# Rework of the kernel's output tail: the first half leaves through a VectorE block transpose and blockwise stores, and the second half is finished and copied out in smaller pieces

A Trainium2 kernel in raw Bass, reviewed for correctness before it was run.

## The reference

~~~python
import numpy as np
import jax
import jax.numpy as jnp
def _softmax(x, axis=-1):
    return jax.nn.softmax(x, axis=axis)
def _gelu(x):
    return jax.nn.gelu(x, approximate=True)
def _silu(x):
    return jax.nn.silu(x)
def _sigmoid(x):
    return jax.nn.sigmoid(x)
def _layernorm(x, axis=-1, eps=1e-05):
    m = jnp.mean(x, axis=axis, keepdims=True)
    v = jnp.var(x, axis=axis, keepdims=True)
    return (x - m) / jnp.sqrt(v + eps)
def _scatter_add(tgt, idx, src, axis=0):
    return tgt.at[idx].add(src)
def _segment_sum(src, seg, n):
    return jax.ops.segment_sum(src, seg, n)
kernel_name = 'mk_cond_resid_d1_seqx_r8_4de8da'
def setup_inputs(seed: int=0):
    np.random.seed(seed)
    _w = jnp.asarray
    def _rec_inputs():
        import jax
        import jax.numpy as jnp
        _rk = jax.random.key(seed)
        x = -0.0005207 + 1.001 * jax.random.normal(jax.random.fold_in(_rk, 1), (8, 128, 128), jnp.float32)
        _lenS = 128 - jax.random.randint(jax.random.fold_in(_rk, 7), (8,), 0, max(1, 128 // 4) + 1, jnp.int32)
        _lenS2 = 128 - jax.random.randint(jax.random.fold_in(_rk, 8), (8,), 0, max(1, 128 // 4) + 1, jnp.int32)
        fside_Bx8_0 = jax.random.uniform(jax.random.fold_in(_rk, 11), (8, 8), jnp.float32, 0.0, 0.556406)
        condB_sharedgateprob = jax.random.uniform(jax.random.fold_in(_rk, 12), (8,), jnp.float32, 0.0, 0.794948)
        return (x, fside_Bx8_0, condB_sharedgateprob)
    x, fside_Bx8_0, condB_sharedgateprob = _rec_inputs()
    def _L0_cond_setup():
        import jax, jax.numpy as jnp
        import numpy as np
        E, B, S, D, F = (8, 2, 128, 128, 512)
        key = jax.random.key(seed)
        ks = jax.random.split(key, 9)
        sc_d = 1.0 / np.sqrt(D)
        sc_f = 1.0 / np.sqrt(F)
        hidden_states = jax.random.normal(ks[0], (B, S, D), dtype=jnp.float32)
        gating_probs = jax.nn.softmax(jax.random.normal(ks[1], (B, E), dtype=jnp.float32), axis=-1)
        shared_gate_prob = jax.nn.sigmoid(jax.random.normal(ks[2], (B, 1), dtype=jnp.float32))
        Wg = jax.random.normal(ks[3], (E, D, F), dtype=jnp.float32) * sc_d
        Wu = jax.random.normal(ks[4], (E, D, F), dtype=jnp.float32) * sc_d
        Wd = jax.random.normal(ks[5], (E, F, D), dtype=jnp.float32) * sc_f
        Sg = jax.random.normal(ks[6], (D, F), dtype=jnp.float32) * sc_d
        Su = jax.random.normal(ks[7], (D, F), dtype=jnp.float32) * sc_d
        Sd = jax.random.normal(ks[8], (F, D), dtype=jnp.float32) * sc_f
        return {'hidden_states': hidden_states, 'gating_probs': gating_probs, 'shared_gate_prob': shared_gate_prob, 'Wg': Wg, 'Wu': Wu, 'Wd': Wd, 'Sg': Sg, 'Su': Su, 'Sd': Sd}
    _L0_cond_all = _L0_cond_setup()
    _L0_cond_in = {k: v for k, v in _L0_cond_all.items() if k in ('Wg', 'Wu', 'Wd', 'Sg', 'Su', 'Sd')}
    del _L0_cond_all
    return {'x': x, 'fside_Bx8_0': fside_Bx8_0, 'condB_sharedgateprob': condB_sharedgateprob, 'L0_cond_Wg': _L0_cond_in['Wg'], 'L0_cond_Wu': _L0_cond_in['Wu'], 'L0_cond_Wd': _L0_cond_in['Wd'], 'L0_cond_Sg': _L0_cond_in['Sg'], 'L0_cond_Su': _L0_cond_in['Su'], 'L0_cond_Sd': _L0_cond_in['Sd']}
def reference(x, fside_Bx8_0, condB_sharedgateprob, L0_cond_Wg, L0_cond_Wu, L0_cond_Wd, L0_cond_Sg, L0_cond_Su, L0_cond_Sd):
    import jax
    import jax.numpy as jnp
    def _L0_cond_ref(hidden_states, gating_probs, shared_gate_prob, Wg, Wu, Wd, Sg, Su, Sd):
        import jax, jax.numpy as jnp
        import numpy as np
        E, B, S, D, F = (8, 2, 128, 128, 512)
        h = hidden_states
        g = jnp.einsum('bsd,edf->ebsf', h, Wg)
        u = jnp.einsum('bsd,edf->ebsf', h, Wu)
        expert_outs = jnp.einsum('ebsf,efd->ebsd', jax.nn.silu(g) * u, Wd)
        expert_output = jnp.einsum('be,ebsd->bsd', gating_probs, expert_outs)
        shared = jnp.einsum('bsf,fd->bsd', jax.nn.silu(h @ Sg) * (h @ Su), Sd)
        sg = shared_gate_prob[:, :, None]
        return (1.0 - sg) * expert_output + sg * shared
    x = x + _L0_cond_ref(x, fside_Bx8_0, condB_sharedgateprob[:, None], L0_cond_Wg, L0_cond_Wu, L0_cond_Wd, L0_cond_Sg, L0_cond_Su, L0_cond_Sd)
    return x
_drawn_inputs = setup_inputs
def setup_inputs(seed=0):
    import zlib
    import numpy as np
    out = dict(_drawn_inputs(seed))
    spreads = {}
    factors = {}
    for name, (base, spread) in spreads.items():
        noise = np.random.default_rng([zlib.crc32(name.encode()), seed]).standard_normal(out[name].shape)
        drawn = base * np.exp(spread * noise) if base else spread * noise
        out[name] = jnp.asarray(drawn.astype(out[name].dtype))
    for name, factor in factors.items():
        out[name] = (out[name] * factor).astype(out[name].dtype)
    return out
~~~

## The kernel before

This version passed the check below.

~~~python
from contextlib import ExitStack
import concourse.bass as bass
from concourse import mybir
FP32 = mybir.dt.float32
FP32R = mybir.dt.float32r
BF16 = mybir.dt.bfloat16
ALU = mybir.AluOpType
ACT = mybir.ActivationFunctionType
P = 128
HALVES = 2
LAG = 2
BANKS = 2
HB = 4
GATE, UP, DOWN = range(3)
DMA = 16
WARM_UP = 6
WARM_BETWEEN = 2
def build(nc, x, gates, shared_gate, Wg, Wu, Wd, Sg, Su, Sd, out):
    B, S, D = x.shape
    E, _, F = Wg.shape
    assert S == P and D == P and F % P == 0
    NF = F // P
    UNITS = NF * HALVES
    HBATCH = B // HALVES
    N = HBATCH * S
    NQ = N // P
    PER = P // HBATCH
    HALF_N = N // 2
    HALF_Q = NQ // 2
    MID = (E - 2) // 2
    LAST = (E + 1) * UNITS - 1
    PREPARE = [("slice", 0), ("half", 0)] + [("slice", n) for n in range(1, NF)] + [("half", 1)]
    assert E % 2 == 0 and NF == 4 and UNITS % HB == 0 and UNITS % BANKS == 0 and NQ == 4
    assert LAG == BANKS and HB > LAG and UNITS == LAG + len(PREPARE)
    ctx = ExitStack()
    with ctx:
        def sbuf(name, shape, dtype):
            return ctx.enter_context(nc.sbuf_tensor(name, shape, dtype))
        def sem(name):
            return ctx.enter_context(nc.semaphore(name))
        x_nat = sbuf("x_nat", [P, HALVES, NQ, D], FP32)
        x_t = sbuf("x_t", [P, HALVES, N], FP32)
        x_hi = sbuf("x_hi", [P, HALVES, N], FP32R)
        x_lo = sbuf("x_lo", [P, HALVES, N], FP32R)
        xs = sbuf("xs", [P, HALVES, N], FP32)
        xs_hi = [sbuf(f"xs_hi{i}", [P, HALVES, N], FP32R) for i in range(2)]
        xs_lo = [sbuf(f"xs_lo{i}", [P, HALVES, N], FP32R) for i in range(2)]
        w_raw = [sbuf(f"w_raw{i}", [P, 3, NF, P], FP32) for i in range(2)]
        w_hi = [sbuf(f"w_hi{i}", [P, 3, NF, P], FP32R) for i in range(2)]
        w_lo = [sbuf(f"w_lo{i}", [P, 3, NF, P], FP32R) for i in range(2)]
        silu = [sbuf(f"silu{i}", [P, N], FP32) for i in range(BANKS)]
        h_hi = [sbuf(f"h_hi{i}", [P, N], FP32R) for i in range(HB)]
        h_lo = [sbuf(f"h_lo{i}", [P, N], FP32R) for i in range(HB)]
        h_last = sbuf("h_last", [P, N], FP32)
        gates_sb = sbuf("gates_sb", [P, B, E], FP32)
        sg_sb = sbuf("sg_sb", [P, B], FP32)
        not_sg = sbuf("not_sg", [P, B], FP32)
        coef = sbuf("coef", [P, E, B], FP32)
        ident = sbuf("ident", [P, P], FP32)
        zeros = sbuf("zeros", [P, N], BF16)
        table = sbuf("table", [P, 1], FP32)
        base_t = sbuf("base_t", [P, HALVES, N], FP32)
        y_t = sbuf("y_t", [P, HALVES, N], FP32)
        out_sb = sbuf("out_sb", [P, HALVES, NQ, D], FP32)
        def banks(name, n):
            return [ctx.enter_context(nc.psum_tensor(f"{name}{i}", [P, N], FP32)) for i in range(n)]
        y_ps = banks("y_ps", HALVES)
        g_ps = banks("g_ps", BANKS)
        u_ps = banks("u_ps", BANKS)
        h_ps = banks("h_ps", BANKS)
        first_ps = [y_ps[0], h_ps[0]]
        nat_ps = [g_ps[1], u_ps[0]]
        x_loaded = [sem(f"x_loaded{h}") for h in range(HALVES)]
        sg_loaded = sem("sg_loaded")
        gates_loaded = sem("gates_loaded")
        first_w_loaded = [sem(f"first_w_loaded{k}") for k in range(3)]
        w_loaded = [sem(f"w_loaded{i}") for i in range(2)]
        zeros_set = sem("zeros_set")
        ident_zeroed = sem("ident_zeroed")
        ident_built = sem("ident_built")
        one_minus = sem("one_minus")
        coef_ready = sem("coef_ready")
        x_transposed = sem("x_transposed")
        x_hi_done = sem("x_hi_done")
        x_lo_done = sem("x_lo_done")
        x_t_done = sem("x_t_done")
        first_act_hi = sem("first_act_hi")
        first_dve_hi = sem("first_dve_hi")
        first_dve_lo = sem("first_dve_lo")
        first_pool_lo = sem("first_pool_lo")
        base_scaled = sem("base_scaled")
        base_done = sem("base_done")
        xs_done = sem("xs_done")
        xs_hi_done = sem("xs_hi_done")
        xs_lo_done = sem("xs_lo_done")
        w_hi_done = sem("w_hi_done")
        w_lo_done = sem("w_lo_done")
        gate_done = sem("gate_done")
        up_done = sem("up_done")
        silu_done = sem("silu_done")
        hidden_done = sem("hidden_done")
        h_hi_done = sem("h_hi_done")
        h_lo_done = sem("h_lo_done")
        down_done = sem("down_done")
        y0_ready = sem("y0_ready")
        y0_transposed = sem("y0_transposed")
        first_half_ready = sem("first_half_ready")
        y1_ready = sem("y1_ready")
        nat_done = sem("nat_done")
        nat_copied = [sem(f"nat_copied{p}") for p in range(2)]
        out_stored = [sem(f"out_stored{k}") for k in range(3)]
        x_view = x.rearrange("b s d -> (b s) d").rearrange("(h p q) d -> h p q d", h=HALVES, q=NQ)
        out_view = out.rearrange("b s d -> (b s) d").rearrange("(h p q) d -> h p q d", h=HALVES, q=NQ)
        def in_slices(w):
            return w.rearrange("d (n j) -> d n j", j=P)
        def in_rows(w):
            return w.rearrange("(n p) d -> p n d", p=P)
        def f32(t):
            return t.bitcast(FP32)
        def tokens(t):
            return t.rearrange("p (q b r) -> p q b r", q=NQ, b=HBATCH)
        def by_batch(c):
            return c.unsqueeze(1).unsqueeze(3).to_broadcast([P, NQ, HBATCH, PER])
        block = ctx.enter_context(nc.Block())
        @block.sync
        def _(sp):
            sp.dma_start(w_raw[0][:, GATE, :, :], in_slices(Sg)).then_inc(first_w_loaded[GATE], DMA)
            sp.dma_start(w_raw[0][:, UP, :, :], in_slices(Su)).then_inc(first_w_loaded[UP], DMA)
            sp.dma_start(x_nat[:, 1, :, :], x_view[1]).then_inc(x_loaded[1], DMA)
            sp.dma_start(w_raw[0][:, DOWN, :, :], in_rows(Sd)).then_inc(first_w_loaded[DOWN], DMA)
            def load_expert(r, buf):
                sp.dma_start(w_raw[buf][:, GATE, :, :], in_slices(Wg[r])).then_inc(w_loaded[buf], DMA)
                sp.dma_start(w_raw[buf][:, UP, :, :], in_slices(Wu[r])).then_inc(w_loaded[buf], DMA)
                sp.dma_start(w_raw[buf][:, DOWN, :, :], in_rows(Wd[r])).then_inc(w_loaded[buf], DMA)
            load_expert(0, 1)
            sp.wait_ge(first_act_hi, 2)
            sp.wait_ge(first_dve_hi, 3)
            sp.wait_ge(first_dve_lo, 1)
            sp.wait_ge(first_pool_lo, 5)
            load_expert(1, 0)
            with sp.Fori(0, E // 2 - 1) as i:
                sp.wait_ge(w_lo_done, 2 * NF * i + NF)
                load_expert(2 * i + 2, 1)
                sp.wait_ge(w_lo_done, 2 * NF * i + 2 * NF)
                load_expert(2 * i + 3, 0)
            sp.wait_ge(first_half_ready, 1)
            sp.dma_start(out_view[0], out_sb[:, 0, :, :]).then_inc(out_stored[0], DMA)
            sp.wait_ge(nat_copied[0], 1)
            sp.dma_start(out_view[1][:, 0:HALF_Q, :], out_sb[:, 1, 0:HALF_Q, :]).then_inc(out_stored[1], DMA)
            sp.wait_ge(out_stored[0], DMA)
            sp.wait_ge(out_stored[1], DMA)
            sp.wait_ge(out_stored[2], DMA)
        @block.gpsimd
        def _(pool):
            pool.memset(ident[:, :], 0.0).then_inc(ident_zeroed, 1)
            pool.wait_ge(ident_zeroed, 1)
            pool.affine_select(out=ident[:, :], in_=ident[:, :], compare_op=ALU.not_equal, fill=1.0,
                               base=0, pattern=[[-1, P]], channel_multiplier=1).then_inc(ident_built, 1)
            pool.dma_start(sg_sb[:, :], shared_gate.partition_broadcast(P)).then_inc(sg_loaded, DMA)
            pool.dma_start(gates_sb[:, :, :], gates.partition_broadcast(P)).then_inc(gates_loaded, DMA)
            def first_lo(k, n, m):
                pool.tensor_tensor(w_lo[0][:, k, n:m, :], w_raw[0][:, k, n:m, :],
                                   f32(w_hi[0][:, k, n:m, :]), ALU.subtract).then_inc(first_pool_lo, 1)
            pool.wait_ge(first_act_hi, 1)
            first_lo(GATE, 2, 4)
            pool.wait_ge(first_act_hi, 2)
            first_lo(UP, 0, 2)
            pool.wait_ge(first_dve_hi, 2)
            first_lo(UP, 2, 4)
            pool.wait_ge(first_dve_hi, 3)
            first_lo(DOWN, 0, 1)
            first_lo(DOWN, 1, 4)
            def whole_tokens(h):
                pool.wait_ge(x_hi_done, h + 2)
                pool.wait_ge(x_lo_done, h + 2)
                pool.tensor_tensor(x_t[:, h, :], f32(x_hi[:, h, :]), f32(x_lo[:, h, :]), ALU.add)\
                    .then_inc(x_t_done, 1)
            def prepare(e, buf, halves_before, slices_before, first=False):
                for h in range(HALVES):
                    if first:
                        whole_tokens(h)
                        pool.wait_ge(x_t_done, h + 1)
                    else:
                        pool.wait_ge(xs_hi_done, halves_before - HALVES + h + 1)
                        pool.wait_ge(xs_lo_done, halves_before - HALVES + h + 1)
                    c = coef[:, e - 1, h * HBATCH:(h + 1) * HBATCH]
                    pool.tensor_tensor(tokens(xs[:, h, :]), tokens(x_t[:, h, :]), by_batch(c), ALU.mult)\
                        .then_inc(xs_done, 1)
                def slice_lo(n):
                    pool.wait_ge(w_hi_done, slices_before + n + 1)
                    pool.tensor_tensor(w_lo[buf][:, :, n, :], w_raw[buf][:, :, n, :],
                                       f32(w_hi[buf][:, :, n, :]), ALU.subtract).then_inc(w_lo_done, 1)
                def half_lo(h):
                    pool.wait_ge(xs_hi_done, halves_before + h + 1)
                    pool.tensor_tensor(xs_lo[buf][:, h, :], xs[:, h, :], f32(xs_hi[buf][:, h, :]),
                                       ALU.subtract).then_inc(xs_lo_done, 1)
                for kind, n in PREPARE:
                    (slice_lo if kind == "slice" else half_lo)(n)
            pool.wait_ge(coef_ready, 1)
            prepare(1, 1, 0, 0, first=True)
            with pool.Fori(0, E // 2 - 1) as i:
                for q in range(2):
                    prepare(2 * i + 2 + q, q, 2 * HALVES * i + HALVES * (q + 1),
                            2 * NF * i + NF * (q + 1))
            prepare(E, 0, HALVES * (E - 1), NF * (E - 1))
            for h in range(HALVES):
                pool.wait_ge(base_scaled, h + 1)
                pool.tensor_tensor(base_t[:, h, :], base_t[:, h, :], x_t[:, h, :], ALU.add)\
                    .then_inc(base_done, 1)
        @block.scalar
        def _(act):
            act.dma_start(x_nat[:, 0, :, :], x_view[0]).then_inc(x_loaded[0], DMA)
            act.wait_ge(zeros_set, 1)
            act.activation(table[:, :], zeros[:, 0:1], ACT.Silu)
            def first_hi(k, n, m):
                act.wait_ge(first_w_loaded[k], DMA)
                act.activation(w_hi[0][:, k, n:m, :], w_raw[0][:, k, n:m, :], ACT.Copy)\
                   .then_inc(first_act_hi, 1)
            for i in range(2):
                act.wait_ge(x_transposed, i + 1)
                act.activation(x_hi[:, 0, i * HALF_N:(i + 1) * HALF_N], first_ps[i][:, 0:HALF_N], ACT.Copy)\
                   .then_inc(x_hi_done, 1)
            first_hi(GATE, 2, 4)
            first_hi(UP, 0, 2)
            def second_x_hi():
                act.wait_ge(x_transposed, 3)
                act.activation(x_hi[:, 1, :], y_ps[1][:, :], ACT.Copy).then_inc(x_hi_done, 1)
            def xs_hi_half(h, buf, halves_before):
                act.wait_ge(xs_done, halves_before + h + 1)
                act.activation(xs_hi[buf][:, h, :], xs[:, h, :], ACT.Copy).then_inc(xs_hi_done, 1)
            def w_hi_slice(n, buf, loads):
                act.wait_ge(w_loaded[buf], 3 * DMA * loads)
                act.activation(w_hi[buf][:, :, n, :], w_raw[buf][:, :, n, :], ACT.Copy)\
                   .then_inc(w_hi_done, 1)
            def silu_of(n, k):
                act.wait_ge(gate_done, n + 1)
                act.activation(silu[k % BANKS][:, :], g_ps[k % BANKS][:, :], ACT.Silu)\
                   .then_inc(silu_done, 1)
            def hidden_hi(n, k):
                act.wait_ge(hidden_done, n + 1)
                act.activation(h_hi[k % HB][:, :], h_ps[k % BANKS][:, :], ACT.Copy)\
                   .then_inc(h_hi_done, 1)
            def split_next(k, buf, halves_before, loads):
                kind, n = PREPARE[k - LAG]
                if kind == "slice":
                    w_hi_slice(n, buf, loads)
                else:
                    xs_hi_half(n, buf, halves_before)
            def routed_units(base, nxt):
                for k in range(UNITS):
                    silu_of(base + k, k)
                    if nxt is not None and k == LAG:
                        act.wait_ge(down_done, base)
                    if nxt is not None and k >= LAG:
                        split_next(k, *nxt)
                    if nxt is not None or k < UNITS - 1:
                        hidden_hi(base + k, k)
            for k in range(BANKS):
                silu_of(k, k)
            hidden_hi(0, 0)
            second_x_hi()
            hidden_hi(1, 1)
            for k in range(BANKS, UNITS):
                silu_of(k, k)
                split_next(k, 1, 0, 1)
                hidden_hi(k, k)
            with act.Fori(0, E // 2 - 1) as i:
                base = 2 * UNITS * i + UNITS
                routed_units(base, (0, 2 * HALVES * i + HALVES, i + 1))
                routed_units(base + UNITS, (1, 2 * HALVES * i + 2 * HALVES, i + 2))
            routed_units((E - 1) * UNITS, (0, (E - 1) * HALVES, E // 2))
            routed_units(E * UNITS, None)
            act.wait_ge(y0_transposed, 1)
            act.activation(out_sb[:, 0, :, :], g_ps[0][:, :].rearrange("p (q d) -> p q d", q=NQ), ACT.Copy)\
               .then_inc(first_half_ready, 1)
            act.wait_ge(nat_done, 1)
            act.activation(out_sb[:, 1, 0:HALF_Q, :],
                           nat_ps[0][:, 0:HALF_N].rearrange("p (q d) -> p q d", q=HALF_Q), ACT.Copy)\
               .then_inc(nat_copied[0], 1)
            act.wait_ge(nat_copied[1], 1)
            act.dma_start(out_view[1][:, HALF_Q:NQ, :], out_sb[:, 1, HALF_Q:NQ, :]).then_inc(out_stored[2], DMA)
        @block.vector
        def _(dve):
            dve.memset(zeros[:, :], 0.0).then_inc(zeros_set, 1)
            def first_hi(k, n, m):
                dve.tensor_copy(w_hi[0][:, k, n:m, :], w_raw[0][:, k, n:m, :]).then_inc(first_dve_hi, 1)
            dve.wait_ge(first_w_loaded[GATE], DMA)
            first_hi(GATE, 0, 2)
            dve.wait_ge(first_dve_hi, 1)
            dve.tensor_tensor(w_lo[0][:, GATE, 0:2, :], w_raw[0][:, GATE, 0:2, :],
                              f32(w_hi[0][:, GATE, 0:2, :]), ALU.subtract).then_inc(first_dve_lo, 1)
            for i in range(2):
                cols = slice(i * HALF_N, (i + 1) * HALF_N)
                dve.wait_ge(x_hi_done, i + 1)
                dve.tensor_tensor(x_lo[:, 0, cols], first_ps[i][:, 0:HALF_N], f32(x_hi[:, 0, cols]),
                                  ALU.subtract).then_inc(x_lo_done, 1)
            dve.wait_ge(first_w_loaded[UP], DMA)
            first_hi(UP, 2, 4)
            dve.wait_ge(first_w_loaded[DOWN], DMA)
            first_hi(DOWN, 0, 4)
            def hidden(n, k, first=False, to=None):
                dve.wait_ge(silu_done, n + 1)
                dve.wait_ge(up_done, n + 1)
                if not first:
                    dve.wait_ge(h_lo_done, n - BANKS + 1)
                dve.tensor_tensor((to or h_ps[k % BANKS])[:, :], silu[k % BANKS][:, :], u_ps[k % BANKS][:, :],
                                  ALU.mult).then_inc(hidden_done, 1)
            def hidden_lo(n, k):
                dve.wait_ge(h_hi_done, n + 1)
                dve.tensor_tensor(h_lo[k % HB][:, :], h_ps[k % BANKS][:, :], f32(h_hi[k % HB][:, :]),
                                  ALU.subtract).then_inc(h_lo_done, 1)
            def scale_base(h):
                dve.wait_ge(down_done, NF * (h + 1))
                c = sg_sb[:, h * HBATCH:(h + 1) * HBATCH]
                dve.tensor_tensor(tokens(base_t[:, h, :]), tokens(y_ps[h][:, :]), by_batch(c), ALU.mult)\
                   .then_inc(base_scaled, 1)
            hidden(0, 0, first=True)
            hidden(1, 1, first=True)
            hidden_lo(0, 0)
            dve.wait_ge(x_hi_done, 3)
            dve.tensor_tensor(x_lo[:, 1, :], y_ps[1][:, :], f32(x_hi[:, 1, :]), ALU.subtract)\
               .then_inc(x_lo_done, 1)
            dve.wait_ge(sg_loaded, DMA)
            dve.tensor_scalar(not_sg[:, :], sg_sb[:, :], -1.0, 1.0, ALU.mult, ALU.add)\
               .then_inc(one_minus, 1)
            dve.wait_ge(gates_loaded, DMA)
            dve.wait_ge(one_minus, 1)
            dve.tensor_tensor(coef[:, :, :].rearrange("p e b -> p b e"), gates_sb[:, :, :],
                              not_sg[:, :].unsqueeze(2).to_broadcast([P, B, E]), ALU.mult)\
               .then_inc(coef_ready, 1)
            for k in range(2, UNITS):
                hidden(k, k)
                hidden_lo(k - 1, k - 1)
            for k in range(UNITS):
                hidden(UNITS + k, k)
                hidden_lo(UNITS + k - 1, (k - 1) % UNITS)
                if k == 0:
                    scale_base(0)
                if k == 3:
                    scale_base(1)
            with dve.Fori(2, E) as e:
                for k in range(UNITS):
                    hidden(UNITS * e + k, k)
                    hidden_lo(UNITS * e + k - 1, (k - 1) % UNITS)
            for k in range(UNITS - 1):
                hidden(UNITS * E + k, k)
                hidden_lo(UNITS * E + k - 1, (k - 1) % UNITS)
                if k == UNITS - 2:
                    dve.wait_ge(down_done, LAST + 1 - NF)
                    dve.wait_ge(base_done, 1)
                    dve.tensor_tensor(y_t[:, 0, :], y_ps[0][:, :], base_t[:, 0, :], ALU.add)\
                       .then_inc(y0_ready, 1)
            hidden_lo(LAST - 1, UNITS - 2)
            hidden(LAST, UNITS - 1, to=h_last)
            dve.wait_ge(down_done, LAST)
            dve.wait_ge(base_done, 2)
            for i in range(2):
                cols = slice(i * HALF_N, (i + 1) * HALF_N)
                dve.tensor_tensor(y_t[:, 1, cols], y_ps[1][:, cols], base_t[:, 1, cols], ALU.add)\
                   .then_inc(y1_ready, 1)
            dve.wait_ge(nat_done, 2)
            dve.tensor_copy(out_sb[:, 1, HALF_Q:NQ, :],
                            nat_ps[1][:, 0:HALF_N].rearrange("p (q d) -> p q d", q=HALF_Q))\
               .then_inc(nat_copied[1], 1)
        @block.tensor
        def _(pe):
            def warm(n):
                for _ in range(n):
                    pe.matmul(u_ps[1][:, :], zeros[:, 0:P], zeros[:, :], start=True, stop=True)
            pe.wait_ge(zeros_set, 1)
            warm(WARM_UP)
            pe.wait_ge(ident_built, 1)
            def down(n, k, buf, begin=False):
                f, h = k % NF, k // NF
                hi, lo = w_hi[buf][:, DOWN, f, :], w_lo[buf][:, DOWN, f, :]
                pe.wait_ge(h_hi_done, n + 1)
                pe.matmul(y_ps[h][:, :], lo, h_hi[k % HB][:, :], start=begin, stop=False,
                          skip_group_check=True)
                pe.matmul(y_ps[h][:, :], hi, h_hi[k % HB][:, :], start=False, stop=False,
                          skip_group_check=True)
                pe.wait_ge(h_lo_done, n + 1)
                pe.matmul(y_ps[h][:, :], hi, h_lo[k % HB][:, :], start=False,
                          stop=f == NF - 1, skip_group_check=True)\
                  .then_inc(down_done, 1)
            pe.wait_ge(x_loaded[0], DMA)
            for i in range(2):
                for q in range(HALF_Q):
                    last = pe.transpose(first_ps[i][:, q * P:(q + 1) * P], x_nat[:, 0, i * HALF_Q + q, :],
                                        ident[:, :])
                last.then_inc(x_transposed, 1)
            warm(WARM_BETWEEN)
            pe.wait_ge(first_dve_hi, 1)
            for i in range(2):
                cols = slice(i * HALF_N, (i + 1) * HALF_N)
                pe.wait_ge(x_hi_done, i + 1)
                for f in range(BANKS):
                    pe.matmul(g_ps[f][:, cols], w_hi[0][:, GATE, f, :], x_hi[:, 0, cols], start=i == 0,
                              stop=False, skip_group_check=True)
            pe.wait_ge(first_dve_lo, 1)
            for f in range(BANKS):
                pe.matmul(g_ps[f][:, :], w_lo[0][:, GATE, f, :], x_hi[:, 0, :], start=False, stop=False,
                          skip_group_check=True)
            pe.wait_ge(x_lo_done, 2)
            for f in range(BANKS):
                pe.matmul(g_ps[f][:, :], w_hi[0][:, GATE, f, :], x_lo[:, 0, :], start=False, stop=True,
                          skip_group_check=True).then_inc(gate_done, 1)
            pe.wait_ge(first_act_hi, 2)
            for f in range(BANKS):
                pe.matmul(u_ps[f][:, :], w_hi[0][:, UP, f, :], x_hi[:, 0, :], start=True, stop=False,
                          skip_group_check=True)
            for f in range(BANKS):
                pe.matmul(u_ps[f][:, :], w_hi[0][:, UP, f, :], x_lo[:, 0, :], start=False, stop=False,
                          skip_group_check=True)
            pe.wait_ge(first_pool_lo, 2)
            for f in range(BANKS):
                pe.matmul(u_ps[f][:, :], w_lo[0][:, UP, f, :], x_hi[:, 0, :], start=False, stop=True,
                          skip_group_check=True).then_inc(up_done, 1)
            pe.wait_ge(x_loaded[1], DMA)
            for q in range(NQ):
                last = pe.transpose(y_ps[1][:, q * P:(q + 1) * P], x_nat[:, 1, q, :], ident[:, :])
            last.then_inc(x_transposed, 1)
            for k in range(BANKS, UNITS):
                f, h = k % NF, k // NF
                g, u = g_ps[k % BANKS], u_ps[k % BANKS]
                if k == NF:
                    pe.wait_ge(x_hi_done, 3)
                    pe.wait_ge(x_lo_done, 3)
                pe.wait_ge(silu_done, k - BANKS + 1)
                pe.wait_ge(first_act_hi, 1)
                pe.matmul(g[:, :], w_hi[0][:, GATE, f, :], x_hi[:, h, :], start=True, stop=False)
                pe.matmul(g[:, :], w_hi[0][:, GATE, f, :], x_lo[:, h, :], start=False, stop=False)
                pe.wait_ge(first_pool_lo, 1)
                pe.matmul(g[:, :], w_lo[0][:, GATE, f, :], x_hi[:, h, :], start=False, stop=True)\
                  .then_inc(gate_done, 1)
                pe.wait_ge(hidden_done, k - BANKS + 1)
                pe.wait_ge(first_dve_hi, 2)
                pe.matmul(u[:, :], w_hi[0][:, UP, f, :], x_hi[:, h, :], start=True, stop=False)
                pe.matmul(u[:, :], w_hi[0][:, UP, f, :], x_lo[:, h, :], start=False, stop=False)
                pe.wait_ge(first_pool_lo, 3)
                pe.matmul(u[:, :], w_lo[0][:, UP, f, :], x_hi[:, h, :], start=False, stop=True)\
                  .then_inc(up_done, 1)
                pe.wait_ge(first_dve_hi, 3)
                pe.wait_ge(first_pool_lo, 4 if k == BANKS else 5)
                down(k - LAG, k - LAG, 0, begin=(k - LAG) % NF == 0)
            def routed_expert(base, buf, halves_before, slices_before, first=False, last=False):
                for k in range(UNITS):
                    f, h = k % NF, k // NF
                    g, u = g_ps[k % BANKS], u_ps[k % BANKS]
                    if h == 0:
                        pe.wait_ge(w_lo_done, slices_before + f + 1)
                    if f == 0:
                        pe.wait_ge(xs_lo_done, halves_before + h + 1)
                    pe.wait_ge(silu_done, base + k - BANKS + 1)
                    hi, lo = w_hi[buf][:, GATE, f, :], w_lo[buf][:, GATE, f, :]
                    pe.matmul(g[:, :], hi, x_hi[:, h, :], start=True, stop=False)
                    pe.matmul(g[:, :], hi, x_lo[:, h, :], start=False, stop=False)
                    pe.matmul(g[:, :], lo, x_hi[:, h, :], start=False, stop=True).then_inc(gate_done, 1)
                    pe.wait_ge(hidden_done, base + k - BANKS + 1)
                    hi, lo = w_hi[buf][:, UP, f, :], w_lo[buf][:, UP, f, :]
                    pe.matmul(u[:, :], hi, xs_hi[buf][:, h, :], start=True, stop=False)
                    pe.matmul(u[:, :], hi, xs_lo[buf][:, h, :], start=False, stop=False)
                    pe.matmul(u[:, :], lo, xs_hi[buf][:, h, :], start=False, stop=True)\
                      .then_inc(up_done, 1)
                    if last and k == UNITS - 1:
                        pe.wait_ge(y0_ready, 1)
                        for q in range(NQ):
                            turned = pe.transpose(g_ps[0][:, q * P:(q + 1) * P],
                                                  y_t[:, 0, q * P:(q + 1) * P], ident[:, :])
                        turned.then_inc(y0_transposed, 1)
                    begin = first and k >= LAG and (k - LAG) % NF == 0
                    if begin:
                        pe.wait_ge(base_scaled, (k - LAG) // NF + 1)
                    down(base + k - LAG, (k - LAG) % UNITS, buf if k >= LAG else 1 - buf, begin=begin)
            routed_expert(UNITS, 1, 0, 0, first=True)
            with pe.Fori(0, MID) as i:
                for q in range(2):
                    routed_expert(2 * UNITS * i + UNITS * (q + 2), q,
                                  2 * HALVES * i + HALVES * (q + 1), 2 * NF * i + NF * (q + 1))
            routed_expert(E * UNITS, 0, HALVES * (E - 1), NF * (E - 1), last=True)
            down(LAST - 1, UNITS - 2, 0)
            pe.wait_ge(hidden_done, LAST + 1)
            for q in range(NQ):
                bank, at = nat_ps[q // HALF_Q], q % HALF_Q
                pe.matmul(bank[:, at * D:(at + 1) * D], h_last[:, q * P:(q + 1) * P],
                          w_raw[0][:, DOWN, NF - 1, :], start=at == 0, stop=False, skip_group_check=True)
            for i in range(2):
                pe.wait_ge(y1_ready, i + 1)
                for at in range(HALF_Q):
                    q = i * HALF_Q + at
                    turned = pe.matmul(nat_ps[i][:, at * D:(at + 1) * D], y_t[:, 1, q * P:(q + 1) * P],
                                       ident[:, :], start=False, stop=True, is_transpose=True,
                                       skip_group_check=True)
                turned.then_inc(nat_done, 1)
_INS = ["x", "fside_Bx8_0", "condB_sharedgateprob", "L0_cond_Wg", "L0_cond_Wu", "L0_cond_Wd",
        "L0_cond_Sg", "L0_cond_Su", "L0_cond_Sd"]
def kernel(**inputs):
    import numpy as _np
    import concourse.bacc as _bacc
    from concourse import mybir as _mybir
    from concourse.bass_utils import run_bass_kernel_spmd as _run
    nc = _bacc.Bacc("TRN2", target_bir_lowering=False, num_devices=1)
    arrays, args = {}, []
    for name in _INS:
        a = _np.ascontiguousarray(inputs[name])
        arrays[f"in_{name}"] = a
        args.append(nc.dram_tensor(f"in_{name}", a.shape, _mybir.dt.from_np(a.dtype),
                                   kind="ExternalInput").ap())
    shape = arrays["in_x"].shape
    out = nc.dram_tensor("out", shape, _mybir.dt.float32, kind="ExternalOutput").ap()
    build(nc, *args, out)
    r = _run(nc, [arrays], core_ids=[0])
    return r.results[0]["out"]
~~~

## The change

The change takes the first half's final transpose off TensorE. VectorE turns the finished `y_t[:, 0, :]` in 32×32 blocks as soon as that half is complete, and four DMAs put the blocks in place in DRAM while the last units still run. For the second half, TensorE finishes the last two token groups one at a time, so VectorE can copy the first while TensorE finishes the second and ScalarE copies that one. The aim is a shorter serial tail after the last hidden unit.

~~~diff
--- before.py
+++ after.py
@@ -10,8 +10,9 @@
 HALVES = 2
 LAG = 2
 BANKS = 2
 HB = 4
+BLK = 32
 GATE, UP, DOWN = range(3)
 DMA = 16
 WARM_UP = 6
 WARM_BETWEEN = 2
@@ -60,9 +61,10 @@
         zeros = sbuf("zeros", [P, N], BF16)
         table = sbuf("table", [P, 1], FP32)
         base_t = sbuf("base_t", [P, HALVES, N], FP32)
         y_t = sbuf("y_t", [P, HALVES, N], FP32)
-        out_sb = sbuf("out_sb", [P, HALVES, NQ, D], FP32)
+        y_blk = sbuf("y_blk", [P, N], FP32)
+        out_sb = sbuf("out_sb", [P, NQ, D], FP32)
         def banks(name, n):
             return [ctx.enter_context(nc.psum_tensor(f"{name}{i}", [P, N], FP32)) for i in range(n)]
         y_ps = banks("y_ps", HALVES)
         g_ps = banks("g_ps", BANKS)
@@ -102,14 +104,14 @@
         h_hi_done = sem("h_hi_done")
         h_lo_done = sem("h_lo_done")
         down_done = sem("down_done")
         y0_ready = sem("y0_ready")
-        y0_transposed = sem("y0_transposed")
-        first_half_ready = sem("first_half_ready")
+        y0_turned = sem("y0_turned")
         y1_ready = sem("y1_ready")
         nat_done = sem("nat_done")
-        nat_copied = [sem(f"nat_copied{p}") for p in range(2)]
-        out_stored = [sem(f"out_stored{k}") for k in range(3)]
+        nat_copied = [sem(f"nat_copied{p}") for p in range(3)]
+        blocks_stored = [sem(f"blocks_stored{c}") for c in range(P // BLK)]
+        out_stored = [sem(f"out_stored{k}") for k in range(2)]
         x_view = x.rearrange("b s d -> (b s) d").rearrange("(h p q) d -> h p q d", h=HALVES, q=NQ)
         out_view = out.rearrange("b s d -> (b s) d").rearrange("(h p q) d -> h p q d", h=HALVES, q=NQ)
         def in_slices(w):
             return w.rearrange("d (n j) -> d n j", j=P)
@@ -142,15 +144,19 @@
                 sp.wait_ge(w_lo_done, 2 * NF * i + NF)
                 load_expert(2 * i + 2, 1)
                 sp.wait_ge(w_lo_done, 2 * NF * i + 2 * NF)
                 load_expert(2 * i + 3, 0)
-            sp.wait_ge(first_half_ready, 1)
-            sp.dma_start(out_view[0], out_sb[:, 0, :, :]).then_inc(out_stored[0], DMA)
+            sp.wait_ge(y0_turned, 1)
+            for c in range(P // BLK):
+                to = out_view[0][:, :, c * BLK:(c + 1) * BLK].rearrange("(s j) q d -> j q s d", j=BLK)
+                sp.dma_start(to, y_blk[c * BLK:(c + 1) * BLK, :].rearrange("j (q s d) -> j q s d", q=NQ, d=BLK))\
+                  .then_inc(blocks_stored[c], DMA)
             sp.wait_ge(nat_copied[0], 1)
-            sp.dma_start(out_view[1][:, 0:HALF_Q, :], out_sb[:, 1, 0:HALF_Q, :]).then_inc(out_stored[1], DMA)
+            sp.dma_start(out_view[1][:, 0:HALF_Q, :], out_sb[:, 0:HALF_Q, :]).then_inc(out_stored[0], DMA)
+            for c in range(P // BLK):
+                sp.wait_ge(blocks_stored[c], DMA)
             sp.wait_ge(out_stored[0], DMA)
             sp.wait_ge(out_stored[1], DMA)
-            sp.wait_ge(out_stored[2], DMA)
         @block.gpsimd
         def _(pool):
             pool.memset(ident[:, :], 0.0).then_inc(ident_zeroed, 1)
             pool.wait_ge(ident_zeroed, 1)
@@ -269,17 +275,17 @@
                 routed_units(base, (0, 2 * HALVES * i + HALVES, i + 1))
                 routed_units(base + UNITS, (1, 2 * HALVES * i + 2 * HALVES, i + 2))
             routed_units((E - 1) * UNITS, (0, (E - 1) * HALVES, E // 2))
             routed_units(E * UNITS, None)
-            act.wait_ge(y0_transposed, 1)
-            act.activation(out_sb[:, 0, :, :], g_ps[0][:, :].rearrange("p (q d) -> p q d", q=NQ), ACT.Copy)\
-               .then_inc(first_half_ready, 1)
             act.wait_ge(nat_done, 1)
-            act.activation(out_sb[:, 1, 0:HALF_Q, :],
+            act.activation(out_sb[:, 0:HALF_Q, :],
                            nat_ps[0][:, 0:HALF_N].rearrange("p (q d) -> p q d", q=HALF_Q), ACT.Copy)\
                .then_inc(nat_copied[0], 1)
+            act.wait_ge(nat_done, 3)
+            act.activation(out_sb[:, NQ - 1, :], nat_ps[1][:, D:2 * D], ACT.Copy).then_inc(nat_copied[2], 1)
             act.wait_ge(nat_copied[1], 1)
-            act.dma_start(out_view[1][:, HALF_Q:NQ, :], out_sb[:, 1, HALF_Q:NQ, :]).then_inc(out_stored[2], DMA)
+            act.wait_ge(nat_copied[2], 1)
+            act.dma_start(out_view[1][:, HALF_Q:NQ, :], out_sb[:, HALF_Q:NQ, :]).then_inc(out_stored[1], DMA)
         @block.vector
         def _(dve):
             dve.memset(zeros[:, :], 0.0).then_inc(zeros_set, 1)
             def first_hi(k, n, m):
@@ -344,13 +350,16 @@
                     hidden_lo(UNITS * e + k - 1, (k - 1) % UNITS)
             for k in range(UNITS - 1):
                 hidden(UNITS * E + k, k)
                 hidden_lo(UNITS * E + k - 1, (k - 1) % UNITS)
-                if k == UNITS - 2:
+                if k == NF + 1:
                     dve.wait_ge(down_done, LAST + 1 - NF)
                     dve.wait_ge(base_done, 1)
                     dve.tensor_tensor(y_t[:, 0, :], y_ps[0][:, :], base_t[:, 0, :], ALU.add)\
                        .then_inc(y0_ready, 1)
+                if k == NF + 2:
+                    dve.wait_ge(y0_ready, 1)
+                    dve.transpose(y_blk[:, :], y_t[:, 0, :]).then_inc(y0_turned, 1)
             hidden_lo(LAST - 1, UNITS - 2)
             hidden(LAST, UNITS - 1, to=h_last)
             dve.wait_ge(down_done, LAST)
             dve.wait_ge(base_done, 2)
@@ -358,11 +367,9 @@
                 cols = slice(i * HALF_N, (i + 1) * HALF_N)
                 dve.tensor_tensor(y_t[:, 1, cols], y_ps[1][:, cols], base_t[:, 1, cols], ALU.add)\
                    .then_inc(y1_ready, 1)
             dve.wait_ge(nat_done, 2)
-            dve.tensor_copy(out_sb[:, 1, HALF_Q:NQ, :],
-                            nat_ps[1][:, 0:HALF_N].rearrange("p (q d) -> p q d", q=HALF_Q))\
-               .then_inc(nat_copied[1], 1)
+            dve.tensor_copy(out_sb[:, HALF_Q, :], nat_ps[1][:, 0:D]).then_inc(nat_copied[1], 1)
         @block.tensor
         def _(pe):
             def warm(n):
                 for _ in range(n):
@@ -441,9 +448,9 @@
                   .then_inc(up_done, 1)
                 pe.wait_ge(first_dve_hi, 3)
                 pe.wait_ge(first_pool_lo, 4 if k == BANKS else 5)
                 down(k - LAG, k - LAG, 0, begin=(k - LAG) % NF == 0)
-            def routed_expert(base, buf, halves_before, slices_before, first=False, last=False):
+            def routed_expert(base, buf, halves_before, slices_before, first=False):
                 for k in range(UNITS):
                     f, h = k % NF, k // NF
                     g, u = g_ps[k % BANKS], u_ps[k % BANKS]
                     if h == 0:
@@ -460,14 +467,8 @@
                     pe.matmul(u[:, :], hi, xs_hi[buf][:, h, :], start=True, stop=False)
                     pe.matmul(u[:, :], hi, xs_lo[buf][:, h, :], start=False, stop=False)
                     pe.matmul(u[:, :], lo, xs_hi[buf][:, h, :], start=False, stop=True)\
                       .then_inc(up_done, 1)
-                    if last and k == UNITS - 1:
-                        pe.wait_ge(y0_ready, 1)
-                        for q in range(NQ):
-                            turned = pe.transpose(g_ps[0][:, q * P:(q + 1) * P],
-                                                  y_t[:, 0, q * P:(q + 1) * P], ident[:, :])
-                        turned.then_inc(y0_transposed, 1)
                     begin = first and k >= LAG and (k - LAG) % NF == 0
                     if begin:
                         pe.wait_ge(base_scaled, (k - LAG) // NF + 1)
                     down(base + k - LAG, (k - LAG) % UNITS, buf if k >= LAG else 1 - buf, begin=begin)
@@ -475,23 +476,29 @@
             with pe.Fori(0, MID) as i:
                 for q in range(2):
                     routed_expert(2 * UNITS * i + UNITS * (q + 2), q,
                                   2 * HALVES * i + HALVES * (q + 1), 2 * NF * i + NF * (q + 1))
-            routed_expert(E * UNITS, 0, HALVES * (E - 1), NF * (E - 1), last=True)
+            routed_expert(E * UNITS, 0, HALVES * (E - 1), NF * (E - 1))
             down(LAST - 1, UNITS - 2, 0)
             pe.wait_ge(hidden_done, LAST + 1)
-            for q in range(NQ):
+            def natural(q):
                 bank, at = nat_ps[q // HALF_Q], q % HALF_Q
                 pe.matmul(bank[:, at * D:(at + 1) * D], h_last[:, q * P:(q + 1) * P],
                           w_raw[0][:, DOWN, NF - 1, :], start=at == 0, stop=False, skip_group_check=True)
-            for i in range(2):
-                pe.wait_ge(y1_ready, i + 1)
-                for at in range(HALF_Q):
-                    q = i * HALF_Q + at
-                    turned = pe.matmul(nat_ps[i][:, at * D:(at + 1) * D], y_t[:, 1, q * P:(q + 1) * P],
-                                       ident[:, :], start=False, stop=True, is_transpose=True,
-                                       skip_group_check=True)
-                turned.then_inc(nat_done, 1)
+            def rest(q):
+                bank, at = nat_ps[q // HALF_Q], q % HALF_Q
+                return pe.matmul(bank[:, at * D:(at + 1) * D], y_t[:, 1, q * P:(q + 1) * P], ident[:, :],
+                                 start=False, stop=True, is_transpose=True, skip_group_check=True)
+            natural(0)
+            natural(1)
+            natural(2)
+            pe.wait_ge(y1_ready, 1)
+            rest(0)
+            rest(1).then_inc(nat_done, 1)
+            natural(3)
+            pe.wait_ge(y1_ready, 2)
+            rest(2).then_inc(nat_done, 1)
+            rest(3).then_inc(nat_done, 1)
 _INS = ["x", "fside_Bx8_0", "condB_sharedgateprob", "L0_cond_Wg", "L0_cond_Wu", "L0_cond_Wd",
         "L0_cond_Sg", "L0_cond_Su", "L0_cond_Sd"]
 def kernel(**inputs):
     import numpy as _np
~~~

## The check

The check is the build for the chip, then a run in the instruction-level simulator with its race detector on. The run must end, and the outputs must be finite and agree with the reference within bounds. The ways it can end:

A. it passes
B. a data race: two accesses to the same memory (SBUF, PSUM or DRAM) that nothing orders, a PSUM bank conflict among them
C. a semaphore race: a wait that different increments can meet, or an increment or clear that is not ordered with a wait and can change what the wait sees
D. deadlock or hang: instructions wait on each other for ever, whether the build finds the cycle, the simulator stops, or the run times out
E. NaN or inf turns up in an output or on the way
F. wrong values: finite, but they differ from the reference by more than the check allows
G. a read of memory that was never written or still holds another tile's data, or an access out of bounds
H. the build refuses the kernel: no space, an operand or instruction that the hardware rules do not allow, or a check of the builder such as low-precision accumulation
I. the chip stops the program with an error

## The review, before the run

**Early y0 add (deadlock).** The add moves to `k == NF + 1`, which is k = 5, and waits `down_done >= LAST + 1 - NF` = 68. TensorE issues `down(67)` in its own k = 5, after the gate and up matmuls of unit 69. That `down` needs `h_lo_done` 68, which VectorE produced at k = 4. `hidden(69)` needs `up_done` 70, which TensorE gives before `down(67)`. There is no cycle. From unit 68 on, `down` writes only `y_ps[1]`, so reading `y_ps[0]` here is safe.

**Block transpose.** `dve.wait_ge(y0_ready, 1)` orders the read of `y_t[:, 0, :]` after its write, on the same engine. The Trainium skill's VectorE page says that 32×32 blocks are transposed independently. So `y_blk[32c+j, 128q+32s+i]` holds feature 32c+i of token p = 32s+j, group q. The views `"(s j) q d -> j q s d"` and `"j (q s d) -> j q s d"` agree with that index by index.

**Block stores.** The four stores wait `y0_turned` and write disjoint feature ranges. Each has its own semaphore, and each is waited at 16. The earlier version already had unordered interleaved stores to `out_view[1]`, so interleaving alone is no fault. Each store has four logical dims, [32, 4, 4, 32]. The DRAM side folds to three because the j step 512 equals 4·128, and the SBUF side is contiguous per partition. A builder limit on DMA dims is a residual risk.

**Space and semaphores.** `out_sb` shrinks by 2 KiB per partition and `y_blk` adds 2 KiB. There are three more semaphores.

**Removed TensorE wait.** Nothing else relied on TensorE's old wait for `y0_ready`. `natural` still follows `hidden_done >= 72`. That covers the silu read of `g_ps[1]` and the last read of `u_ps[0]`.

**Accumulation in nat_ps.** In `u_ps[0]` the order is `natural(2)` (start), `natural(3)`, `rest(2)`, `rest(3)`. `natural(3)` has start=False on columns whose bits `natural(2)` cleared, so it overwrites. The fp32 transposes then add. Per bank this is the old order.

**nat_done counts.** TensorE alone increments it, after `rest(1)`, `rest(2)` and `rest(3)`. ScalarE waits 1 and 3, and VectorE waits 2. The last store waits `nat_copied[1]` and `nat_copied[2]`, so both pieces of `out_sb[:, HALF_Q:NQ, :]` have been written.

**PSUM bank of the last two groups: the least trusted place.** `nat_ps[1]` is `u_ps[0]`, a [128, 512] fp32 tensor that fills one 2 KiB bank. Group 2 uses columns 0–127 and group 3 uses columns 128–255 of that bank, on the same 128 partitions. `rest(2).then_inc(nat_done, 1)` brings the count to 2. That releases `dve.tensor_copy(out_sb[:, HALF_Q, :], nat_ps[1][:, 0:D])`.

TensorE's next instruction is `rest(3).then_inc(nat_done, 1)`, which writes the same bank in all four quadrants. No wait stands between `rest(2)` and `rest(3)`, and VectorE does not wait for 3. The VectorE read and the TensorE write are therefore unordered. A full-array fp32 matmul issued straight behind `rest(2)` will plausibly still be in flight when the copy starts.

A second pair follows. ScalarE reads `nat_ps[1][:, D:2 * D]` after count 3, with no order against VectorE's read of the same bank. The Trainium skill's PSUM page says that two engines on one bank × quadrant collide even at disjoint columns, reads against reads included.

The earlier version incremented once per bank, after both groups, and gave that bank to one reader. Its `first_ps` halves also sit in different banks. No other place traced in either version lets two engines share a bank without order. The bytes are disjoint, so a purely byte-level detector would pass it. A bank-level one reports the TensorE write against the VectorE read.

**Numerics.** The first half now moves by copies only, and the second half's arithmetic is unchanged.

Chances: A 0.22, B 0.56, C 0.01, D 0.02, E 0.01, F 0.03, G 0.01, H 0.13, I 0.01.

Forecast: B

## The result

The version failed with a data race.

~~~text
PsumBankConflict: PSUM bank conflict (core 0): DVE READ(u_ps0) and the earlier PE WRITE(u_ps0) both use PSUM bank 4, partitions 0-31, and nothing orders them: the earlier instruction is PE instruction #671 and engine DVE is only synchronized with PE instructions through #670. Two engines may not access one 2048-byte PSUM bank within the same 32-partition quadrant at the same time, reads included and whether or not their bytes overlap (here partitions 0-127 on PE and 0-127 on DVE): the bank is one single-ported RAM per partition and the hardware does not arbitrate. On trn2 the NEFF runs to completion and NRT reports TRAINIUM_NC_ERROR_TYPE_PSUM_COLLISION (NRT_EXEC_COMPLETED_WITH_ERR, code 1004), a colliding read can return corrupted data and a colliding Activation or DVE write is mostly dropped; measured for every pairing of a PE write, an Activation read or write and a DVE read or write in one block, clean across quadrants and across banks. Order the two with a semaphore wait, or put them on different banks. (neuron-cc's scheduler fences such pairs, in a pass concourse does not run; Tile serializes the accesses to each PSUM bank.)
Prior Instruction I-1511 :  PE Matmult out=[dt.float32@u_ps0_set+128:[[512, 128], [1, 128]]] in=[dt.float32@ident_set:[[128, 128], [1, 128]], dt.float32@y_t_set+896:[[1024, 128], [1, 128]]] start_tensor_calc=False stop_tensor_calc=True is_transpose=True tile_size=(128, 128) tile_position=(0, 0)  update:S[nat_done]++1
Current Instruction I-825 : DVE TensorCopy wait:S[nat_done]>=2 out=[dt.float32@out_sb_set+256:[[512, 128], [1, 128]]] in=[dt.float32@u_ps0_set:[[512, 128], [1, 128]]]  update:S[nat_copied1]++1
~~~

## The repair

A later version passed the same check. Against the failing version:

~~~diff
--- before.py
+++ after.py
@@ -12,6 +12,7 @@
 BANKS = 2
 HB = 4
 BLK = 32
+NAT = [(0, 0), (0, 1), (1, 0), (2, 0)]
 GATE, UP, DOWN = range(3)
 DMA = 16
 WARM_UP = 6
@@ -71,7 +72,7 @@
         u_ps = banks("u_ps", BANKS)
         h_ps = banks("h_ps", BANKS)
         first_ps = [y_ps[0], h_ps[0]]
-        nat_ps = [g_ps[1], u_ps[0]]
+        nat_ps = [g_ps[1], u_ps[0], y_ps[0]]
         x_loaded = [sem(f"x_loaded{h}") for h in range(HALVES)]
         sg_loaded = sem("sg_loaded")
         gates_loaded = sem("gates_loaded")
@@ -281,7 +282,7 @@
                            nat_ps[0][:, 0:HALF_N].rearrange("p (q d) -> p q d", q=HALF_Q), ACT.Copy)\
                .then_inc(nat_copied[0], 1)
             act.wait_ge(nat_done, 3)
-            act.activation(out_sb[:, NQ - 1, :], nat_ps[1][:, D:2 * D], ACT.Copy).then_inc(nat_copied[2], 1)
+            act.activation(out_sb[:, NQ - 1, :], nat_ps[2][:, 0:D], ACT.Copy).then_inc(nat_copied[2], 1)
             act.wait_ge(nat_copied[1], 1)
             act.wait_ge(nat_copied[2], 1)
             act.dma_start(out_view[1][:, HALF_Q:NQ, :], out_sb[:, HALF_Q:NQ, :]).then_inc(out_stored[1], DMA)
@@ -481,12 +482,12 @@
             down(LAST - 1, UNITS - 2, 0)
             pe.wait_ge(hidden_done, LAST + 1)
             def natural(q):
-                bank, at = nat_ps[q // HALF_Q], q % HALF_Q
-                pe.matmul(bank[:, at * D:(at + 1) * D], h_last[:, q * P:(q + 1) * P],
+                bank, at = NAT[q]
+                pe.matmul(nat_ps[bank][:, at * D:(at + 1) * D], h_last[:, q * P:(q + 1) * P],
                           w_raw[0][:, DOWN, NF - 1, :], start=at == 0, stop=False, skip_group_check=True)
             def rest(q):
-                bank, at = nat_ps[q // HALF_Q], q % HALF_Q
-                return pe.matmul(bank[:, at * D:(at + 1) * D], y_t[:, 1, q * P:(q + 1) * P], ident[:, :],
+                bank, at = NAT[q]
+                return pe.matmul(nat_ps[bank][:, at * D:(at + 1) * D], y_t[:, 1, q * P:(q + 1) * P], ident[:, :],
                                  start=False, stop=True, is_transpose=True, skip_group_check=True)
             natural(0)
             natural(1)
@@ -494,6 +495,7 @@
             pe.wait_ge(y1_ready, 1)
             rest(0)
             rest(1).then_inc(nat_done, 1)
+            pe.wait_ge(y0_ready, 1)
             natural(3)
             pe.wait_ge(y1_ready, 2)
             rest(2).then_inc(nat_done, 1)
~~~

## Which parts matter

Each of these was run through the same check:

- the repair without its part at lines 497 to 497 (from `natural(3)`) of the failing version: passed the check
- only the part of the repair at lines 284 to 284 (from `act.activation(out_sb[:, NQ - 1, :], nat_ps[1][:, D:2 * D], ACT.Copy).`) of the failing version: was refused by the build ("IndexError: list index out of range /   line 517, in kernel: build(nc, *args, out) /   line 216, in build: @block.scalar")
- the repair without its part at lines 74 to 74 (from `nat_ps = [g_ps[1], u_ps[0]]`) of the failing version: was refused by the build ("IndexError: list index out of range /   line 519, in kernel: build(nc, *args, out) /   line 217, in build: @block.scalar")
- the repair without its part at lines 284 to 284 (from `act.activation(out_sb[:, NQ - 1, :], nat_ps[1][:, D:2 * D], ACT.Copy).`) of the failing version: failed with a data race ("PsumBankConflict: PSUM bank conflict (core 0): Activation READ(u_ps0) and the earlier DVE READ(u_ps0) both use PSUM bank 4, partitions 0-31, and nothing orders them: the earlier instruction is DVE instruction #160 and engine Activation is only synchronized with DVE instructions through #159. Two engines may not access one 2048-byte PSUM bank within the same 32-partition quadrant at the same time, reads included and whether or not their bytes overlap (here partitions 0-127 on DVE and 0-127 on Activation): the bank is one single-ported RAM per partition an")
- only the part of the repair at lines 15 to 15 (from `GATE, UP, DOWN = range(3)`) of the failing version: failed with a data race, as before
- only the part of the repair at lines 74 to 74 (from `nat_ps = [g_ps[1], u_ps[0]]`) of the failing version: failed with a data race, as before

## Why

The fault is a wait whose count stayed the same while the increment behind it moved.

Before the change, TensorE incremented `nat_done` once per bank, after both token groups of that bank. Count 2 therefore meant that `nat_ps[1]`, which is `u_ps[0]`, would not be written again. The new tail ends with `rest(2).then_inc(nat_done, 1)` followed by `rest(3).then_inc(nat_done, 1)`. Count 2 now comes after `rest(2)`, but VectorE still has `dve.wait_ge(nat_done, 2)`.

Groups 2 and 3 share one bank. With `bank, at = nat_ps[q // HALF_Q], q % HALF_Q`, group 2 goes to `u_ps[0]` columns 0–127 and group 3 to columns 128–255. `u_ps[0]` is [128, 512] fp32, which is 2048 bytes per partition, so it fills one bank.

The message matches this instruction by instruction. The prior access writes `u_ps0_set+128` and reads `y_t_set+896`. That offset is 512 + 3·128, half 1 and q = 3, so the instruction is `rest(3)`, PE #671. The current access is the copy to `out_sb_set+256`, which is `out_sb[:, HALF_Q, :]`. Its wait is met by the increment on the instruction directly before `rest(3)`, so VectorE is synchronized only through #670. The columns are disjoint, but the bank and the quadrants are the same.

A second unordered pair sat behind the first. ScalarE reads `nat_ps[1][:, D:2 * D]` after count 3, and nothing ordered that against VectorE's read. The repair run without its change to that line shows the pair: "Activation READ(u_ps0) and the earlier DVE READ(u_ps0)". Raising VectorE's wait to 3 would order the TensorE write but leave these two reads unordered. That version was not run.

The repair gives group 3 a bank of its own. Three pieces act together:

- `NAT = [(0, 0), (0, 1), (1, 0), (2, 0)]`, used inside `natural` and `rest`, sends group 3 to bank index 2.
- `nat_ps = [g_ps[1], u_ps[0], y_ps[0]]` supplies that bank.
- ScalarE reads `nat_ps[2][:, 0:D]` instead of the second quarter of `u_ps[0]`.

After this, `rest(2)` is the last TensorE write to `u_ps[0]` and VectorE is its only later reader. `rest(3)` is the last write to `y_ps[0]` and ScalarE is its only later reader. That removes the overlap itself, so it is a cure and does not merely silence the check.

`y_ps[0]` is free by then. No `down` after unit 67 writes it, and VectorE's add into `y_t[:, 0, :]` has read it. It still holds the old sum, but `at` is now 0 for group 3, so `natural(3)` starts a fresh group and overwrites.

The runs of parts agree. Adding only `NAT`, or only the longer `nat_ps`, leaves the same race because neither moves group 3. Using index 2 without the longer list is refused with "IndexError: list index out of range".

The added `pe.wait_ge(y0_ready, 1)` is not needed by this check, since the repair passed without it. The code suggests why: TensorE has already waited for `hidden_done` at `LAST + 1`, and VectorE issues `hidden(LAST, ...)` after the y0 add.

The block transpose, the four block stores and the earlier y0 add have nothing to do with the fault, and they stand unchanged in the passing version.

The evidence does not show whether the failing version's values would have been right. The edits inside `natural` and `rest` were not run alone.

## On a chip

Yes, it can do harm whenever the copy and the matmul really overlap, and `rest(3)` is issued directly behind the increment that releases the copy. The Trainium skill's PSUM page says the hardware does not arbitrate such a pair: the run ends with status 1004 and colliding reads mostly return wrong data, reads against reads included. How often the two would overlap in this kernel was not measured.

## The review in hindsight

The review named the exact pair the tool reported and chose the right outcome. The deciding step was to read the increments one instruction at a time: `rest(2).then_inc(nat_done, 1)` brings the count to 2, and "No wait stands between `rest(2)` and `rest(3)`". It also mapped columns 0–127 and 128–255 onto one 2 KiB bank instead of stopping at disjoint bytes.

The second pair it listed, ScalarE's read against VectorE's read, was confirmed by the run that left out the ScalarE line.

Its argument that the matmul "will plausibly still be in flight" was not needed, because the message rests on missing order and not on timing. The leftover doubt about DMA dims did not come true, and the finding that the early y0 add makes no cycle held: the passing version keeps both.

## What to carry to other kernels

When one completion increment is split into several, recheck every wait on that semaphore, because an unchanged count can now be met earlier. When a PSUM result is drained in smaller pieces, list writers and readers by bank and 32-partition quadrant, not by column. If TensorE still writes the bank, or a second engine reads or writes it, either order the accesses or give each piece its own bank, and check that every earlier access to that bank is ordered before the new use. Giving the piece its own bank is what passed here.
